# Low-part weight subtractions of units 13 to 15 moved from the GPSIMD stream to the Vector stream, with the edge-tile and edge-peak loops split to hold them

A Trainium2 kernel in raw Bass, reviewed for correctness before it was run.

## The reference

~~~python
import numpy as np
import jax
import jax.numpy as jnp
def _softmax(x, axis=-1):
    return jax.nn.softmax(x, axis=axis)
def _gelu(x):
    return jax.nn.gelu(x, approximate=True)
def _silu(x):
    return jax.nn.silu(x)
def _sigmoid(x):
    return jax.nn.sigmoid(x)
def _layernorm(x, axis=-1, eps=1e-05):
    m = jnp.mean(x, axis=axis, keepdims=True)
    v = jnp.var(x, axis=axis, keepdims=True)
    return (x - m) / jnp.sqrt(v + eps)
def _scatter_add(tgt, idx, src, axis=0):
    return tgt.at[idx].add(src)
def _segment_sum(src, seg, n):
    return jax.ops.segment_sum(src, seg, n)
kernel_name = 'mk_gnn_ffn_d1_gnn_r64_720781'
def setup_inputs(seed: int=0):
    np.random.seed(seed)
    _w = jnp.asarray
    def _rec_inputs():
        import jax
        import jax.numpy as jnp
        _gk = jax.random.key(seed)
        x = -0.0003929 + 0.9999 * jax.random.normal(jax.random.fold_in(_gk, 1), (256, 1024), jnp.float32)
        src = jax.random.randint(jax.random.fold_in(_gk, 2), (8192,), 0, 256, jnp.int32)
        dst = jnp.minimum((256 * jax.random.uniform(jax.random.fold_in(_gk, 3), (8192,)) ** 2.0).astype(jnp.int32), 16383)
        _o = jnp.argsort(dst, stable=True)
        src = src[_o]
        dst = dst[_o]
        return (x, src, dst)
    x, src, dst = _rec_inputs()
    def _L0_gnn_setup():
        import jax, jax.numpy as jnp
        import numpy as np
        NH, NO = (64, 192)
        N = NH + NO
        E_HH, E_OO, E_HO = (128, 640, 256)
        E = E_HH + E_OO + E_HO
        D = 1024
        key = jax.random.key(seed)
        ks = jax.random.split(key, 12)
        w = lambda k, s: jax.random.normal(k, s, jnp.float32) * 0.02
        return {'n_f': jax.random.normal(ks[0], (N, D), jnp.float32), 'W_hh': w(ks[1], (2 * D, D)), 'b_hh': jnp.zeros((D,), jnp.float32), 'W_oo': w(ks[2], (2 * D, D)), 'b_oo': jnp.zeros((D,), jnp.float32), 'W_ho': w(ks[3], (2 * D, D)), 'b_ho': jnp.zeros((D,), jnp.float32), 'W_a': w(ks[4], (D, 1)), 'b_a': jnp.zeros((1,), jnp.float32), 'W_hn': w(ks[5], (2 * D, D)), 'b_hn': jnp.zeros((D,), jnp.float32), 'W_on': w(ks[6], (2 * D, D)), 'b_on': jnp.zeros((D,), jnp.float32), 'edge_src': jax.random.randint(ks[7], (E,), 0, N, jnp.int32), 'edge_dst': jax.random.randint(ks[8], (E,), 0, N, jnp.int32)}
    _L0_gnn_all = _L0_gnn_setup()
    _L0_gnn_in = {k: v for k, v in _L0_gnn_all.items() if k in ('W_hh', 'b_hh', 'W_oo', 'b_oo', 'W_ho', 'b_ho', 'W_a', 'b_a', 'W_hn', 'b_hn', 'W_on', 'b_on')}
    del _L0_gnn_all
    def _L0_ffn_setup():
        import jax, jax.numpy as jnp
        import numpy as np
        TOP_K = 4
        key = jax.random.key(seed)
        ks = jax.random.split(key, 5)
        B, T, D = (2, 1024, 1024)
        P, PD = (256, 32)
        return {'x': jax.random.normal(ks[0], (B, T, D), dtype=jnp.float32), 'hasher_w': jax.random.normal(ks[1], (PD, D), dtype=jnp.float32) * 0.03, 'keys': jax.random.normal(ks[2], (P, PD), dtype=jnp.float32) * 0.1, 'values_down': jax.random.normal(ks[3], (P, D, PD), dtype=jnp.float32) * 0.01, 'values_up': jax.random.normal(ks[4], (P, PD, D), dtype=jnp.float32) * 0.01, 'scale': jnp.full((1,), 0.1, dtype=jnp.float32)}
    _L0_ffn_all = _L0_ffn_setup()
    _L0_ffn_in = {k: v for k, v in _L0_ffn_all.items() if k in ('hasher_w', 'keys', 'values_down', 'values_up', 'scale')}
    del _L0_ffn_all
    return {'x': x, 'src': src, 'dst': dst, 'L0_gnn_W_hh': _L0_gnn_in['W_hh'], 'L0_gnn_b_hh': _L0_gnn_in['b_hh'], 'L0_gnn_W_oo': _L0_gnn_in['W_oo'], 'L0_gnn_b_oo': _L0_gnn_in['b_oo'], 'L0_gnn_W_ho': _L0_gnn_in['W_ho'], 'L0_gnn_b_ho': _L0_gnn_in['b_ho'], 'L0_gnn_W_a': _L0_gnn_in['W_a'], 'L0_gnn_b_a': _L0_gnn_in['b_a'], 'L0_gnn_W_hn': _L0_gnn_in['W_hn'], 'L0_gnn_b_hn': _L0_gnn_in['b_hn'], 'L0_gnn_W_on': _L0_gnn_in['W_on'], 'L0_gnn_b_on': _L0_gnn_in['b_on'], 'L0_ffn_hasher_w': _L0_ffn_in['hasher_w'], 'L0_ffn_keys': _L0_ffn_in['keys'], 'L0_ffn_values_down': _L0_ffn_in['values_down'], 'L0_ffn_values_up': _L0_ffn_in['values_up'], 'L0_ffn_scale': _L0_ffn_in['scale']}
def reference(x, src, dst, L0_gnn_W_hh, L0_gnn_b_hh, L0_gnn_W_oo, L0_gnn_b_oo, L0_gnn_W_ho, L0_gnn_b_ho, L0_gnn_W_a, L0_gnn_b_a, L0_gnn_W_hn, L0_gnn_b_hn, L0_gnn_W_on, L0_gnn_b_on, L0_ffn_hasher_w, L0_ffn_keys, L0_ffn_values_down, L0_ffn_values_up, L0_ffn_scale):
    import jax
    import jax.numpy as jnp
    def _L0_gnn_ref(n_f, W_hh, b_hh, W_oo, b_oo, W_ho, b_ho, W_a, b_a, W_hn, b_hn, W_on, b_on, edge_src, edge_dst):
        import jax, jax.numpy as jnp
        import numpy as np
        NH, NO = (64, 192)
        N = NH + NO
        E_HH, E_OO, E_HO = (128, 640, 256)
        E = E_HH + E_OO + E_HO
        D = 1024
        feat = jnp.concatenate([n_f[edge_src], n_f[edge_dst]], axis=1)
        e_hh = jax.nn.relu(feat[:E_HH] @ W_hh + b_hh)
        e_oo = jax.nn.relu(feat[E_HH:E_HH + E_OO] @ W_oo + b_oo)
        e_ho = jax.nn.relu(feat[E_HH + E_OO:] @ W_ho + b_ho)
        e_f = jnp.concatenate([e_hh, e_oo, e_ho], axis=0)
        logit = (e_f @ W_a + b_a)[:, 0]
        m = jax.lax.stop_gradient(jax.ops.segment_max(logit, edge_dst, num_segments=N))
        ex = jnp.exp(logit - m[edge_dst])
        den = jax.ops.segment_sum(ex, edge_dst, num_segments=N)
        alpha = ex / den[edge_dst]
        z_f = jax.ops.segment_sum(alpha[:, None] * n_f[edge_src], edge_dst, num_segments=N)
        nf2 = jnp.concatenate([n_f, z_f], axis=1)
        h_new = jax.nn.relu(nf2[:NH] @ W_hn + b_hn)
        o_new = jax.nn.relu(nf2[NH:] @ W_on + b_on)
        return jnp.concatenate([h_new, o_new], axis=0)
    def _L0_ffn_ref(x, hasher_w, keys, values_down, values_up, scale):
        import jax, jax.numpy as jnp
        import numpy as np
        TOP_K = 4
        h = jnp.einsum('btd,pd->btp', x, hasher_w)
        sim = jnp.einsum('btp,np->btn', h, keys)
        vals, idx = jax.lax.top_k(sim, TOP_K)
        w = jax.nn.softmax(vals, axis=-1)
        out = jnp.zeros_like(x)
        for k in range(TOP_K):
            ik = idx[..., k]
            vd = values_down[ik]
            vu = values_up[ik]
            proj = jax.nn.silu(jnp.einsum('btd,btdp->btp', x, vd))
            o = jnp.einsum('btp,btpd->btd', proj, vu)
            out = out + o * w[..., k:k + 1]
        return x + out * scale
    x = x + _L0_gnn_ref(_layernorm(x, axis=-1), L0_gnn_W_hh, L0_gnn_b_hh, L0_gnn_W_oo, L0_gnn_b_oo, L0_gnn_W_ho, L0_gnn_b_ho, L0_gnn_W_a, L0_gnn_b_a, L0_gnn_W_hn, L0_gnn_b_hn, L0_gnn_W_on, L0_gnn_b_on, src, dst)
    x = x + _L0_ffn_ref(_layernorm(x, axis=-1)[None], L0_ffn_hasher_w, L0_ffn_keys, L0_ffn_values_down, L0_ffn_values_up, L0_ffn_scale)[0]
    return x
_drawn_inputs = setup_inputs
def setup_inputs(seed=0):
    import zlib
    import numpy as np
    out = dict(_drawn_inputs(seed))
    spreads = {'L0_gnn_b_hh': (0.0, 2.0),
     'L0_gnn_b_oo': (0.0, 2.0),
     'L0_gnn_b_ho': (0.0, 2.0),
     'L0_gnn_b_hn': (0.0, 0.1),
     'L0_gnn_b_on': (0.0, 0.1)}
    factors = {'L0_gnn_W_hh': 64.0,
     'L0_gnn_W_oo': 40.526,
     'L0_ffn_hasher_w': 8.0,
     'L0_ffn_keys': 8.0,
     'L0_ffn_values_down': 8.0,
     'L0_ffn_values_up': 8.0}
    for name, (base, spread) in spreads.items():
        noise = np.random.default_rng([zlib.crc32(name.encode()), seed]).standard_normal(out[name].shape)
        drawn = base * np.exp(spread * noise) if base else spread * noise
        out[name] = jnp.asarray(drawn.astype(out[name].dtype))
    for name, factor in factors.items():
        out[name] = (out[name] * factor).astype(out[name].dtype)
    return out
~~~

## The kernel before

This version passed the check below.

Parts that the change does not touch are left out, as marked.

~~~python
from contextlib import ExitStack
import concourse.bass as bass
from concourse import mybir
from concourse.alu_op_type import AluOpType as ALU
F32 = mybir.dt.float32
F32R = mybir.dt.float32r
BF16 = mybir.dt.bfloat16
F16 = mybir.dt.float16
I32 = mybir.dt.int32
U32 = mybir.dt.uint32
ACT = mybir.ActivationFunctionType
RMAX = bass.bass_isa.ReduceOp.max
P = 128
N = 256
NT = N // P
D = 1024
C = D // P
HALF = 512
NH = 64
PADN = N + 2 * NH
PADZ = N + NH
E = 8192
ET = E // P
FIRST_TILE = [0, 1, 6, ET]
BATCH = 2 * P
NB = E // BATCH
STACK_BASE = (64, 0, 128, 192)
STACK_HI = (0, 64, 0, 64)
SPANS = ((1,), (0,), (2,), (3,), (1, 0), (0, 2), (2, 3))
GROUP = 4
EG = ET // GROUP
OB = 8
HEAD_START = 4
POOL_TILES = 40
ACT_TILES = ET - POOL_TILES
ACT_HEAD = 8
XP = 256
PD = 32
TOPK = 4
GX = 16
NG = XP // GX
UNIT = 4096
WUNITS = 20
SLOT_W = WUNITS // 2
LAST = SLOT_W + NG
EPS = 1e-5
NEVER = -3.0e38
BLOCKS = GX * PD // P
def gnn_ffn(nc, x, src, dst, W_hh, b_hh, W_oo, b_oo, W_ho, b_ho, W_a, b_a, W_hn, b_hn, W_on, b_on,
            hasher_w, keys, values_down, values_up, scale, out):
    ctx = ExitStack()
    with ctx:
        def sb(name, shape, dt=F32, where=ctx):
            return where.enter_context(nc.sbuf_tensor(name, shape, dt))
        def sem(name):
            return ctx.enter_context(nc.semaphore(name))
        raw = sb("raw", [P, 2, UNIT])
        whi = sb("whi", [P, 2, UNIT], F32R)
        wlo = sb("wlo", [P, 2, UNIT], F32R)
        xt = sb("xt", [P, NT, D])
        wa_b = xt[:, 1, :]
        nf = sb("nf", [P, NT, D])
        nT_hi = sb("nT_hi", [P, C, PADN], F32R)
        nT_lo = sb("nT_lo", [P, C, PADN], F32R)
        iota = sb("iota", [P, N])
        iota16 = sb("iota16", [P, N], F16)
        node = sb("node", [P, 2])
        stack_neg = sb("stack_neg", [P, 4])
        spare = sb("spare", [P, 1])
        row_no = sb("row_no", [P, 1])
        ident = sb("ident", [P, P])
        sel = sb("sel", [5, 5, P], F32R)
        sel_ones = sb("sel_ones", [5, 1])
        bias_hi = sb("bias_hi", [5, D], F32R)
        bias_lo = sb("bias_lo", [5, D], F32R)
        segmax = sb("segmax", [P, N])
        segall = sb("segall", [P, N])
        logit = sb("logit", [P, ET])
        peak = sb("peak", [P, ET])
        ex = sb("ex", [P, ET])
        ex_16 = sb("ex_16", [P, ET], F16)
        ex_hi = sb("ex_hi", [P, ET])
        ex_lo = sb("ex_lo", [P, ET])
        idx_neg = sb("idx_neg", [P, 2, ET])
        idx_col = sb("idx_col", [P, 2, ET])
        scale_b = sb("scale_b", [P, 1])
        ba_b = sb("ba_b", [P, 1])
        stats = sb("stats", [P, NT, 2, 6])
        mv = sb("mv", [P, NT, 2])
        ln = sb("ln", [P, 5, NT])
        with ExitStack() as early:
            idx_rows = sb("idx_rows", [ET, 2, P], I32, early)
            idx_rowf = sb("idx_rowf", [ET, 2, P], F32, early)
            group_ends = sb("group_ends", [EG, 11], F32, early)
            bias = sb("bias", [5, D], F32, early)
        spans = sb("spans", [1, EG], I32)
        with ExitStack() as edge:
            tab_hi = sb("tab_hi", [P, NT, D], F32R, edge)
            tab_lo = sb("tab_lo", [P, NT, D], F32R, edge)
            tab_dst = sb("tab_dst", [P, 4, D], F32R, edge)
            onehot = sb("onehot", [P, 2, 6, BATCH], F32R, edge)
            node_gap = sb("node_gap", [P, 4, BATCH], F16, edge)
            idx_b = sb("idx_b", [P, 2, 2, BATCH], I32, edge)
# ... lines 104 to 112 left out
        keysT = sb("keysT", [PD, XP])
        with ExitStack() as late:
            pT = sb("pT", [P, NT, N], F32, late)
            rden = sb("rden", [P, N], F32, late)
            with ExitStack() as pairs:
                junk2 = sb("junk2", [P, 4, N], BF16, pairs)
                distance = sb("distance", [P, 4, N], F16, pairs)
# ... lines 120 to 138 left out
        ps = ctx.enter_context(nc.psum_tensor("ps", [P, 8 * HALF], F32))
# ... lines 140 to 180 left out
        segall_ready = sem("segall_ready")
        peak_done = sem("peak_done")
        diff_ready = sem("diff_ready")
        ex_ready = sem("ex_ready")
# ... lines 185 to 217 left out
        stored = sem("stored")
        def pair_of(i):
            return (3, 0, 1, 2, 3, 2)[i] if i < FIRST_TILE[2] else (i - FIRST_TILE[2]) % 4
        def rows(w, half, quarter):
# ... lines 222 to 241 left out
        def _(sp):
# ... lines 243 to 250 left out
                    sp.wait_ge(seg_done, ET)
                    sp.dma_start(xt[:, 1, :], x_v[:, 1, :]).then_inc(x_again, 16)
                    sp.dma_start(hash_w[:], hasher_w).then_inc(hash_loaded, 16)
                    sp.dma_start(keys_n[:], keys.rearrange("(t p) w -> p t w", p=P)).then_inc(hash_loaded, 16)
                dst_ap = raw[:, s, :].rearrange("p (c n) -> p c n", c=4)
                sp.dma_start(dst_ap, unit_source[u]).then_inc(loaded[s], 16)
            sp.wait_ge(lo_ready[0], 2 * SLOT_W)
            sp.dma_start(raw_down, down_v[:, 0:GX, :]).then_inc(loaded[0], 16)
            with sp.Fori(0, NG - 1) as g:
                sp.wait_ge(lo_ready[0], 2 * g + 2 * (SLOT_W + 1))
                sp.dma_start(raw_down, down_v[:, bass.ds((g + 1) * GX, GX), :]).then_inc(loaded[0], 16)
                sp.wait_ge(lo_ready[1], 2 * g + 2 * SLOT_W)
                sp.dma_start(raw_up[1], up_v[:, bass.ds(g * BLOCKS, BLOCKS), :]).then_inc(loaded[1], 16)
            sp.wait_ge(lo_ready[0], 2 * LAST)
            sp.dma_start(raw_up[0], up_v[:, (NG - 1) * BLOCKS:NG * BLOCKS, :]).then_inc(loaded[0], 16)
            out_v = out.rearrange("(t p) n -> p t n", p=P)
            for n in range(2 * NT):
                t, cols = n // 2, slice((n % 2) * HALF, (n % 2 + 1) * HALF)
                sp.wait_ge(out_ready, n + 1)
                sp.dma_start(out_v[:, t, cols], xt[:, t, cols]).then_inc(stored, 16)
            sp.wait_ge(stored, 16 * 2 * NT)
        @block.gpsimd
        def _(pool):
            def load_batch(b, s):
                pool.dma_start(idx_b[:, s, 0, :], src[bass.ds(b * BATCH, BATCH)].partition_broadcast(P))\
                    .then_inc(batch_loaded[s], 16)
                pool.dma_start(idx_b[:, s, 1, :], dst[bass.ds(b * BATCH, BATCH)].partition_broadcast(P))\
                    .then_inc(batch_loaded[s], 16)
            load_batch(0, 0)
            load_batch(1, 1)
            made = [0]
            def constant(ins):
                made[0] += 1
                ins.then_inc(consts, 1)
                pool.wait_ge(consts, made[0])
            nc.gpsimd.memset(ident[:], 0.0).then_inc(pool_chain, 1)
            nc.gpsimd.memset(sel_ones[:], 1.0).then_inc(pool_chain, 1)
            pool.wait_ge(pool_chain, 2)
            constant(nc.gpsimd.affine_select(out=ident[:], in_=ident[:], compare_op=ALU.not_equal, fill=1.0,
                                             base=0, pattern=[[-1, P]], channel_multiplier=1))
            for col, part, base in ((0, 0, NH), (0, NH, 0), (1, 0, P), (1, NH, P + NH)):
                constant(nc.gpsimd.iota(node[part:part + NH, col:col + 1], pattern=[[0, 1]], base=base,
                                        channel_multiplier=1, allow_small_or_imprecise_dtypes=True))
            constant(nc.gpsimd.iota(row_no[:], pattern=[[0, 1]], base=0, channel_multiplier=1,
                                    allow_small_or_imprecise_dtypes=True))
            constant(nc.gpsimd.affine_select(out=sel[:], in_=sel_ones[:].unsqueeze(2).to_broadcast([5, 5, P]),
                                             compare_op=ALU.is_equal, fill=0.0, base=0, pattern=[[-1, 5], [0, P]],
                                             channel_multiplier=1))
            for T in (nT_hi, nT_lo):
                for at in (0, 3 * NH):
                    constant(nc.gpsimd.memset(T[:, :, at:at + NH].bitcast(F32), 0.0))
            constant(nc.gpsimd.iota(iota[:], pattern=[[1, N]], base=0, channel_multiplier=0,
                                    allow_small_or_imprecise_dtypes=True))
            constant(nc.gpsimd.tensor_copy(iota16[:], iota[:]))
            constant(nc.gpsimd.memset(segmax[:], NEVER))
            for q, base in enumerate(STACK_BASE):
                for part in (0, NH):
                    constant(nc.gpsimd.iota(stack_neg[part:part + NH, q:q + 1], pattern=[[0, 1]], base=-base,
                                            channel_multiplier=-1, allow_small_or_imprecise_dtypes=True))
            with pool.Fori(1, NB // 2) as i:
                for s in range(2):
                    pool.wait_ge(onehot_ready, 2 * i - 1 + s)
                    pool.wait_ge(onehot_dst, 2 * i - 1 + s)
                    load_batch(2 * i + s, s)
            def pool_lo(s, n, parts=(0, 1), down=False):
                for j in parts:
                    pool.wait_ge(hi_ready[s], 2 * n + j + 1)
                    nc.gpsimd.tensor_tensor(half(wlo, s, j, down), half(raw, s, j, down),
                                            half(whi, s, j, down).bitcast(F32), ALU.subtract)\
                        .then_inc(lo_ready[s], 1)
            pool_lo(1, 6)
            pool.wait_ge(seg_done, ET)
            nc.gpsimd.partition_all_reduce(segall[:], segmax[:], P, RMAX).then_inc(segall_ready, 1)
            for i in range(POOL_TILES):
                if i == HEAD_START:
                    pool_lo(0, 7)
                    pool_lo(1, 7, parts=(0,))
                nc.gpsimd.tensor_scalar(oh_src[:, ACT_TILES + i, :], iota16[:],
                                        idx_col[:, 0, ACT_TILES + i:ACT_TILES + i + 1], None,
                                        ALU.is_equal).then_inc(src_pool, 1)
            pool_lo(1, 7, parts=(1,))
            nc.gpsimd.memset(ones[:], 1.0).then_inc(pool_chain, 1)
            pool.wait_ge(paired, ET)
            nc.gpsimd.memset(zT_hi[:, :, NH:2 * NH].bitcast(F32), 0.0).then_inc(z_zeroed, 1)
            nc.gpsimd.memset(zT_lo[:, :, NH:2 * NH].bitcast(F32), 0.0).then_inc(z_zeroed, 1)
            pool_lo(0, SLOT_W, down=True)
            pool_lo(0, SLOT_W + 1, parts=(0,), down=True)
        @block.scalar
        def _(act):
            act.dma_start(group_rows, dst.rearrange("(g n) -> g n", g=EG)).then_inc(group_loaded, 16)
            act.dma_start(idx_rows[:, 0, :], src.rearrange("(t p) -> t p", p=P)).then_inc(idx_loaded, 16)
            act.dma_start(idx_rows[:, 1, :], dst.rearrange("(t p) -> t p", p=P)).then_inc(idx_loaded, 16)
            def root(k, first, last):
                act.wait_ge(var_ready, k)
                nc.scalar.activation(ln[:, 1, first:last], ln[:, 0, first:last], ACT.Sqrt).then_inc(root_ready, 1)
            def turn_hi(k):
                for t in range(NT):
                    act.wait_ge(turned, NT * k + t + 1)
                    for to, at, w in token_columns(k, t):
                        last = nc.scalar.activation(nT_hi[:, :, to:to + w], turned_cn[k][t][:, :, at:at + w], ACT.Copy)
                    last.then_inc(turned_hi, 1)
            def hi(s, n, first=False, down=False, other=False, parts=(0, 1)):
                act.wait_ge(loaded[s], 16 * n + 16)
                for j in parts:
                    if not first:
                        act.wait_ge(used[s], 2 * n + (0 if other else j - 1))
                    nc.scalar.activation(half(whi, s, j, down), half(raw, s, j, down), ACT.Copy)\
                        .then_inc(hi_ready[s], 1)
            root(1, 0, NT)
            for q, b in enumerate((b_hh, b_oo, b_ho, b_hn, b_on)):
                act.dma_start(bias[q:q + 1, :], b.rearrange("(a n) -> a n", a=1)).then_inc(small_loaded, 16)
            act.dma_start(scale_b[:], scale.partition_broadcast(P)).then_inc(small_loaded, 16)
            act.dma_start(ba_b[:], b_a.partition_broadcast(P)).then_inc(edge_loaded, 16)
            act.wait_ge(norm_ready, NT)
            act.dma_start(wa_b, W_a.rearrange("n a -> (n a)").partition_broadcast(P)).then_inc(edge_loaded, 16)
            hi(0, 0, first=True)
            act.wait_ge(small_loaded, 16 * 6)
            nc.scalar.activation(bias_hi[:], bias[:], ACT.Copy).then_inc(bias_ready, 1)
            for h in range(2):
                act.wait_ge(feat_done, h + 1)
                nc.scalar.activation(feat_hi[:, C * h:C * h + C, :].rearrange("p c e -> p (c e)"),
                                     bank(4 + 2 * h, 2), ACT.Copy).then_inc(feathi_ready, 1)
            hi(1, 0, first=True)
            turn_hi(0)
            hi(0, 1)
            hi(1, 1)
            hi(0, 2)
            def stack_onehot(b, s):
                for q in range(4):
                    nc.scalar.activation(node_gap[:, q, :], idx_b[:, s, 1, :], ACT.Abs,
                                         bias=stack_neg[:, q:q + 1]).then_inc(gap_ready, 1)
                for q in range(4):
                    act.wait_ge(gap_ready, 4 * b + (q + 1))
                    last = nc.scalar.activation(onehot[:, s, 2 + q, :], node_gap[:, q, :], ACT.Relu,
                                                bias=1.0, scale=-1.0)
                last.then_inc(onehot_dst, 1)
            act.wait_ge(consts, 22)
            for b in range(2):
                act.wait_ge(batch_loaded[b], 32)
                if b:
                    act.wait_ge(onehot_dst, b)
                stack_onehot(b, b)
            def table_hi(k, h):
                for t in range(NT):
                    if t == 0:
                        act.wait_ge(table_done, 2 * (k - 1) + h + 1)
                    else:
                        act.wait_ge(used[1], 4 * k + 2 * h + 2)
                    act.wait_ge(gathered, FIRST_TILE[k])
                    if h == 0:
                        nc.scalar.activation(tab_hi[:, t, :], bank(2 * t, 2), ACT.Copy).then_inc(tabhi_ready, 1)
# ... lines 402 to 406 left out
            for k in (1, 2):
# ... lines 408 to 413 left out
                for b in range((FIRST_TILE[k] + 4) // 2, (min(FIRST_TILE[k + 1], 8) + 4) // 2):
# ... lines 415 to 417 left out
                    stack_onehot(b, b % 2)
            def next_onehots(it):
                for s in range(2):
                    act.wait_ge(batch_loaded[s], 32 * it + 128)
                    act.wait_ge(gathered, 4 * it + (2 * s + 10))
                    act.wait_ge(onehot_dst, 2 * it + (s + 6))
                    stack_onehot(2 * it + (s + 6), s)
            with act.Fori(0, 3) as it:
                next_onehots(it)
            hi(1, 6, parts=(0,))
            with act.Fori(3, 6) as it:
                next_onehots(it)
            hi(1, 6, parts=(1,))
            with act.Fori(6, ET // 4 - 3) as it:
                next_onehots(it)
            def measure(a, i, s):
                nc.scalar.activation(distance[:, s, :], iota16[:], ACT.Abs, bias=idx_neg[:, a, bass.ds(i, 1)])\
# ... lines 435 to 445 left out
            act.wait_ge(seg_done, ET)
            with act.Fori(0, ACT_HEAD // 4) as m:
                source_rows(m)
            hi(0, 7)
            hi(1, 7)
            with act.Fori(ACT_HEAD // 4, ACT_TILES // 4 - 1) as m:
                source_rows(m)
            act.wait_ge(diff_ready, 1)
# ... lines 454 to 472 left out
            destination_rows(1, 1)
            with act.Fori(1, ET // OB // 2) as m:
                for b in range(2):
                    destination_rows(2 * m + b, b)
            hi(0, 8, parts=(0,))
            act.wait_ge(paired, ET)
            nc.scalar.activation(pT[:], bank(4, 2).rearrange("p (t n) -> p t n", t=NT)[:, :, 0:N], ACT.Copy)\
                .then_inc(pT_ready, 1)
            hi(0, 8, parts=(1,))
            act.wait_ge(z_ready, 1)
            nc.scalar.activation(zT_hi[:, :, 0:NH], high_cn[:, :, 0:NH], ACT.Copy)
# ... lines 484 to 501 left out
            def gT_hi_part(g, to=gT_hi):
                act.wait_ge(gT_done, g + 1)
                nc.scalar.activation(to[:].rearrange("p b n -> p (b n)"), t_cols, ACT.Copy)\
                    .then_inc(gThi_ready, 1)
            hi(0, SLOT_W + 1, down=True, parts=(0,))
            silu(0)
            hi(0, SLOT_W + 1, down=True, parts=(1,))
            hi(1, SLOT_W)
            with act.Fori(1, NG - 1) as g:
                gT_hi_part(g - 1)
                silu(g)
# ... lines 513 to 519 left out
        def _(dve):
            links = [0]
            def link(ins):
                links[0] += 1
                ins.then_inc(chain, 1)
                dve.wait_ge(chain, links[0])
            def lo(s, n, down=False, parts=(0, 1)):
                for j in parts:
                    dve.wait_ge(hi_ready[s], 2 * n + (j + 1))
                    nc.vector.tensor_tensor(half(wlo, s, j, down), half(raw, s, j, down),
# ... lines 530 to 586 left out
            nc.vector.tensor_copy(idx_rowf[:], idx_rows[:]).then_inc(idx_float, 1)
            lo(0, 0)
            dve.wait_ge(bias_ready, 1)
            nc.vector.tensor_tensor(bias_lo[:], bias[:], bias_hi[:].bitcast(F32), ALU.subtract).then_inc(bias_ready, 1)
            for h in range(2):
                dve.wait_ge(feathi_ready, h + 1)
                both = slice(C * h, C * h + C)
                nc.vector.tensor_tensor(feat_lo[:, both, :].rearrange("p c e -> p (c e)"), bank(4 + 2 * h, 2),
                                        feat_hi[:, both, :].rearrange("p c e -> p (c e)").bitcast(F32),
                                        ALU.subtract).then_inc(featlo_ready, 1)
            lo(1, 0)
            turn_lo(0)
            dve.wait_ge(smallT, 1)
            nc.vector.tensor_copy(idx_col[:].rearrange("p a t -> p (a t)"), bank(4)[:, 0:2 * ET])
            nc.vector.tensor_scalar(idx_neg[:].rearrange("p a t -> p (a t)"), bank(4)[:, 0:2 * ET], -1.0, None,
                                    ALU.mult)
            nc.vector.tensor_copy(spans[:], bank(5)[0:1, 0:EG]).then_inc(small_ready, 1)
            lo(0, 1)
            lo(1, 1)
            lo(0, 2)
            def table_lo(k, h):
                for t in range(NT):
                    if h == 0:
                        dve.wait_ge(tabhi_ready, 6 * (k - 1) + t + 1)
                        nc.vector.tensor_tensor(tab_lo[:, t, :], bank(2 * t, 2), tab_hi[:, t, :].bitcast(F32),
                                                ALU.subtract).then_inc(tablo_ready, 1)
                    else:
                        for q in (2 * t, 2 * t + 1):
                            at = STACK_HI[q]
                            dve.wait_ge(tabhi_ready, 6 * (k - 1) + NT + q + 1)
                            nc.vector.tensor_tensor(tab_dst[NH - at:P - at, q, :], bank(4 + 2 * t, 2)[at:at + NH, :],
                                                    tab_dst[at:at + NH, q, :].bitcast(F32),
                                                    ALU.subtract).then_inc(tablo_ready, 1)
            def make_onehot(b, s, free=True):
                dve.wait_ge(batch_loaded[s], 32 * (b // 2 + 1))
                if free:
                    dve.wait_ge(gathered, 2 * b - 2)
                for j in range(NT):
                    last = nc.vector.tensor_scalar(onehot[:, s, j, :], idx_b[:, s, 0, :], node[:, j:j + 1], None,
                                                   ALU.is_equal)
                last.then_inc(onehot_ready, 1)
            def edge_tile(i, q):
                dve.wait_ge(gathered, i + 1)
                nc.vector.scalar_tensor_tensor(out=junk[:], in0=bank(2 * q, 2), scalar=0.0, in1=wa_b[:],
                                               op0=ALU.max, op1=ALU.mult,
                                               accum_out=logit[:, bass.ds(i, 1)]).then_inc(dot_done, 1)
                if not isinstance(i, int) or i:
                    dve.wait_ge(seg_done, i)
                nc.vector.tensor_scalar(pen[:], iota[:], idx_col[:, 1, bass.ds(i, 1)], NEVER,
                                        ALU.not_equal, ALU.mult).then_inc(pen_ready, 1)
                dve.wait_ge(pen_ready, i + 1)
                dve.wait_ge(dot_done, i + 1)
                nc.vector.scalar_tensor_tensor(out=segmax[:], in0=pen[:], scalar=logit[:, bass.ds(i, 1)],
                                               in1=segmax[:], op0=ALU.add, op1=ALU.max).then_inc(seg_done, 1)
            dve.wait_ge(consts, 14)
            make_onehot(0, 0, free=False)
            dve.wait_ge(feat_done, 2)
            make_onehot(1, 1, free=False)
            dve.wait_ge(small_ready, 1)
            dve.wait_ge(edge_loaded, 32)
            edge_tile(0, pair_of(0))
            for k in (1, 2):
                lo(1, 2 * k)
                lo(0, 2 * k + 1)
                table_lo(k, 0)
                lo(1, 2 * k + 1)
                lo(0, 2 * k + 2)
                table_lo(k, 1)
                for i in range(FIRST_TILE[k], min(FIRST_TILE[k + 1], 8)):
                    edge_tile(i, pair_of(i))
                    if i % 2 == 1:
                        make_onehot(i // 2 + 2, (i // 2) % 2)
            def loop_onehot(it, s):
                dve.wait_ge(batch_loaded[s], 32 * it + 128)
                dve.wait_ge(gathered, 4 * it + 2 * s + 10)
                for j in range(NT):
                    last = nc.vector.tensor_scalar(onehot[:, s, j, :], idx_b[:, s, 0, :], node[:, j:j + 1], None,
                                                   ALU.is_equal)
                last.then_inc(onehot_ready, 1)
            LOOPS = ET // 4 - 2
            with dve.Fori(0, LOOPS - 1) as it:
                for j in range(4):
                    edge_tile(4 * it + 8 + j, pair_of(8 + j))
                    if j % 2 == 1:
                        loop_onehot(it, j // 2)
            for i in range(ET - 4, ET):
                edge_tile(i, pair_of(i))
            dve.wait_ge(seg_done, ET)
            link(nc.vector.tensor_scalar(logit[:], logit[:], ba_b[:, 0:1], None, ALU.add))
            dve.wait_ge(segall_ready, 1)
            def edge_peak(i, s):
                nc.vector.scalar_tensor_tensor(out=junk2[:, s, :], in0=iota[:], scalar=idx_col[:, 1, bass.ds(i, 1)],
                                               in1=segall[:], op0=ALU.is_equal, op1=ALU.mult,
                                               accum_out=peak[:, bass.ds(i, 1)]).then_inc(peak_done, 1)
            for s in range(4):
                edge_peak(s, s)
            with dve.Fori(1, ET // 4) as i:
                for s in range(4):
                    dve.wait_ge(peak_done, 4 * i - 3 + s)
                    edge_peak(4 * i + s, s)
            dve.wait_ge(peak_done, ET)
            link(nc.vector.tensor_scalar(peak[:], peak[:], ba_b[:, 0:1], None, ALU.add))
            nc.vector.tensor_tensor(peak[:], logit[:], peak[:], ALU.subtract).then_inc(diff_ready, 1)
            dve.wait_ge(ex_ready, 2)
            link(nc.vector.tensor_copy(ex_hi[:], ex_16[:]))
            nc.vector.tensor_tensor(ex_lo[:], ex[:], ex_hi[:], ALU.subtract).then_inc(ex_split, 1)
            dve.wait_ge(ex_split, 1)
            def onehot_rows(i, s):
                for part, e in enumerate((ex_hi, ex_lo)):
                    last = nc.vector.tensor_scalar(oh_dst[:, s, part, :], iota16[:], idx_col[:, 1, bass.ds(i, 1)],
                                                   e[:, bass.ds(i, 1)], ALU.is_equal, ALU.mult)
                last.then_inc(oh_ready, 1)
            for s in range(OB - 1):
                onehot_rows(s, s)
            with dve.Fori(1, ET // OB) as i:
                for s in range(OB - 1):
                    dve.wait_ge(paired, OB * i + (s - OB + 1))
                    onehot_rows(OB * i + s, s)
            dve.wait_ge(den_ready, 1)
            link(nc.vector.tensor_scalar(rden[:], bank(6)[:, 0:N], 1e-30, None, ALU.max))
            link(nc.vector.reciprocal(rden[:], rden[:]))
            for t in range(NT):
                last = nc.vector.tensor_tensor(pT[:, t, :], pT[:, t, :], rden[:], ALU.mult)
            last.then_inc(pTn_ready, 1)
            dve.wait_ge(hash_turned, 1)
            nc.vector.tensor_copy(hashT[:].rearrange("p c w -> p (c w)"), bank(7)[:, 0:C * PD])
            nc.vector.tensor_copy(keysT[:], bank(7)[0:PD, XP:2 * XP]).then_inc(hash_ready, 1)
            lo(0, 8)
            dve.wait_ge(zhi_ready, 1)
            nc.vector.tensor_tensor(zT_lo[:, :, 0:NH], high_cn[:, :, 0:NH], zT_hi[:, :, 0:NH].bitcast(F32),
                                    ALU.subtract)
            nc.vector.tensor_tensor(zT_lo[:, :, 2 * NH:PADZ], high_cn[:, :, NH:N],
                                    zT_hi[:, :, 2 * NH:PADZ].bitcast(F32), ALU.subtract).then_inc(zlo_ready, 1)
            lo(1, 8)
            lo(0, 9)
            lo(1, 9)
            dve.wait_ge(x_again, 16)
            for t in range(NT):
                if t == 0:
                    dve.wait_ge(nodes_done, 1)
                else:
                    dve.wait_ge(used[1], 2 * SLOT_W)
                nc.vector.scalar_tensor_tensor(out=xt[:, t, :], in0=bank(2 * t, 2), scalar=0.0,
                                               in1=xt[:, t, :], op0=ALU.max, op1=ALU.add).then_inc(x2_ready, 1)
                dve.wait_ge(x2_ready, t + 1)
                layer_norm(2 + t, (t,))
            turn_lo(1)
            dve.wait_ge(hT_done, 1)
            nc.vector.tensor_copy(hT_sb[:], bank(1)[0:PD, 0:N]).then_inc(hT_copied, 1)
            dve.wait_ge(sim_done, 1)
            link(nc.vector.tensor_copy(sim[:], bank(2).rearrange("p (t n) -> p t n", t=NT)))
            for t in range(NT):
                last = nc.vector.max(top[:, t, :], sim[:, t, :])
            link(last)
            for t in range(NT):
                nc.vector.tensor_scalar(tope[:, t, TOPK:2 * TOPK], top[:, t, 0:TOPK], top[:, t, 0:1], None,
                                        ALU.subtract)
                last = nc.vector.max_index(topi[:, t, :], top[:, t, :], sim[:, t, :])
            last.then_inc(top_ready, 1)
            dve.wait_ge(top_ready, 1)
            link(nc.vector.tensor_copy(topf[:], topi[:]))
            dve.wait_ge(tope_ready, NT)
            link(nc.vector.reciprocal(tsum[:, :, 1], tsum[:, :, 0]))
            for t in range(NT):
                link(nc.vector.tensor_scalar(tope[:, t, 0:TOPK], tope[:, t, 0:TOPK], tsum[:, t, 1:2], None, ALU.mult))
                link(nc.vector.tensor_scalar(route[:, t, :], iota[:], topf[:, t, 0:1], tope[:, t, 0:1],
                                             ALU.is_equal, ALU.mult))
                for k in range(1, TOPK):
                    link(nc.vector.tensor_scalar(rtmp[:, t, :], iota[:], topf[:, t, k:k + 1], tope[:, t, k:k + 1],
                                                 ALU.is_equal, ALU.mult))
# ... lines 757 to 770 left out
            dve.wait_ge(lo_ready[0], 2 * (SLOT_W + 1) + 1)
            lo(0, SLOT_W + 1, down=True, parts=(1,))
            for t in range(NT):
                nc.vector.tensor_tensor(xt[:, t, :], xt[:, t, :], nf[:, t, :], ALU.add)
            lo(1, SLOT_W)
            with dve.Fori(1, NG - 1) as g:
                gT_lo_part(g - 1)
                weigh(g)
                lo(0, g + (SLOT_W + 1), down=True)
                lo(1, g + SLOT_W)
            gT_lo_part(NG - 2)
            weigh(NG - 1)
            lo(0, LAST)
            gT_lo_part(NG - 1, gT_last_lo, gT_last_hi)
            for n in range(2 * NT):
# ... lines 786 to 790 left out
        def _(pe):
# ... lines 792 to 827 left out
            w_lo = [wlo[:, s, :].rearrange("p (c n) -> p c n", c=4) for s in range(2)]
            def gather(q, s, odd, stacks=(0, 1, 2, 3), first=None):
                edges = slice(odd * P, (odd + 1) * P)
                for t in range(NT):
                    if first is not None:
                        pe.wait_ge(tablo_ready, 6 * (first - 1) + t + 1)
                    for h in range(2):
                        for part, tab in enumerate((tab_hi, tab_lo)):
# ... lines 836 to 838 left out
                for n in stacks:
                    if first is not None:
                        pe.wait_ge(tablo_ready, 6 * (first - 1) + NT + n + 1)
                    for h in range(2):
                        last = nc.tensor.matmul(bank(2 * q + h), onehot[:, s, 2 + n, edges],
# ... lines 844 to 901 left out
            for k in (1, 2):
# ... lines 903 to 907 left out
                for i in range(FIRST_TILE[k], min(FIRST_TILE[k + 1], 2 * GROUP)):
                    pe.wait_ge(onehot_ready, i // 2 + 1)
                    pe.wait_ge(onehot_dst, i // 2 + 1)
                    if i >= 4:
                        pe.wait_ge(dot_done, i - 1 if i == FIRST_TILE[2] - 1 else i - 3)
                    gather(pair_of(i), (i // 2) % 2, i % 2, first=k if i == FIRST_TILE[k] else None)
            def gather_group(it, stacks):
                for j in range(GROUP):
                    pe.wait_ge(onehot_ready, 2 * it + 5 + j // 2)
                    pe.wait_ge(onehot_dst, 2 * it + 5 + j // 2)
                    pe.wait_ge(dot_done, 4 * it + 5 + j)
                    gather(pair_of(2 * GROUP + j), j // 2, j % 2, stacks)
            with pe.Fori(0, EG - 2) as it:
                span = pe.value_load(spans[0:1, bass.ds(it + 2, 1)], min_val=0, max_val=9)
                for number, stacks in enumerate(SPANS):
                    with pe.If(span == number):
                        gather_group(it, stacks)
                with pe.If(span >= len(SPANS)):
                    gather_group(it, (0, 1, 2, 3))
            pe.wait_ge(dot_done, ET)
            sel_cols = sel[:].rearrange("q b n -> q (b n)")
            for t, first in enumerate((3 * P + NH, 4 * P)):
                for g in range(2):
                    add_bias(bank(2 * t + g), sel_cols[:, first:first + P], g)
            def new_nodes(aT_hi, aT_lo, columns, u, first_kind, stop=False, parts=(0, 1)):
                s = u % 2
                tiles = tuple(enumerate(columns[:1] if first_kind else columns[1:]))
# ... lines 935 to 942 left out
                if stop:
                    for t, at in tiles:
                        for j in parts:
                            if t == 0:
                                pe.wait_ge(lo_ready[s], 2 * (u // 2) + j + 1)
# ... lines 948 to 952 left out
                    return
                for j in parts:
                    pe.wait_ge(lo_ready[s], 2 * (u // 2) + j + 1)
                    for t, at in tiles:
# ... lines 957 to 962 left out
            new_nodes(nT_hi, nT_lo, own, 14, False)
            new_nodes(nT_hi, nT_lo, own, 15, False, parts=(0,))
            def pair(m, s, start=False, stop=False):
                if s == OB - 1:
# ... lines 967 to 977 left out
            for s in range(OB):
                pair(0, s, start=s == 0)
            with pe.Fori(1, ACT_TILES // OB) as m:
                pe.wait_ge(src_act, OB * m + OB)
                for s in range(OB):
                    pair(m, s)
            with pe.Fori(ACT_TILES // OB, ET // OB - 1) as m:
                pe.wait_ge(src_pool, OB * m + (OB - ACT_TILES))
                for s in range(OB):
# ... lines 987 to 1008 left out
            last.then_inc(z_ready, 1)
            new_nodes(nT_hi, nT_lo, own, 15, False, parts=(1,))
            pe.wait_ge(zlo_ready, 1)
            pe.wait_ge(z_zeroed, 2)
# ... lines 1013 to 1062 left out
            turn_group(0)
            with pe.Fori(1, NG - 1) as g:
                pe.wait_ge(silu_ready, g)
                down(g)
# ... lines 1067 to 1083 left out
_INS = ['x', 'src', 'dst', 'L0_gnn_W_hh', 'L0_gnn_b_hh', 'L0_gnn_W_oo', 'L0_gnn_b_oo', 'L0_gnn_W_ho', 'L0_gnn_b_ho',
        'L0_gnn_W_a', 'L0_gnn_b_a', 'L0_gnn_W_hn', 'L0_gnn_b_hn', 'L0_gnn_W_on', 'L0_gnn_b_on', 'L0_ffn_hasher_w',
        'L0_ffn_keys', 'L0_ffn_values_down', 'L0_ffn_values_up', 'L0_ffn_scale']
def kernel(**inputs):
    import numpy as _np
    import concourse.bacc as _bacc
    from concourse import mybir as _mybir
    from concourse.bass_utils import run_bass_kernel_spmd as _run
    nc = _bacc.Bacc("TRN2", target_bir_lowering=False, num_devices=1)
    arrays, args = {}, []
    for name in _INS:
        a = _np.ascontiguousarray(inputs[name])
        arrays[f"in_{name}_dram"] = a
        args.append(nc.dram_tensor(f"in_{name}_dram", a.shape, _mybir.dt.from_np(a.dtype), kind="ExternalInput").ap())
    out = nc.dram_tensor("out_0_dram", (N, D), _mybir.dt.float32, kind="ExternalOutput").ap()
# ... lines 1099 to 1102 left out
~~~

## The change

The change takes the subtractions `raw - whi` for weight units 13, 14 and 15 off GPSIMD, so that GPSIMD can start the all-reduce and the source one-hot rows at once after the edge phase. The Vector engine does them instead: the two halves of unit 13 between pieces of the edge-tile loop, unit 14 halfway through the edge-peak loop and unit 15 after it. The loops are cut in two or three with the same total range, and the waits on `hi_ready` and the increments of `lo_ready` stay the same.

~~~diff
--- before.py
+++ after.py
@@ -29,9 +29,8 @@
 SPANS = ((1,), (0,), (2,), (3,), (1, 0), (0, 2), (2, 3))
 GROUP = 4
 EG = ET // GROUP
 OB = 8
-HEAD_START = 4
 POOL_TILES = 40
 ACT_TILES = ET - POOL_TILES
 ACT_HEAD = 8
 XP = 256
@@ -317,19 +316,14 @@
                     pool.wait_ge(hi_ready[s], 2 * n + j + 1)
                     nc.gpsimd.tensor_tensor(half(wlo, s, j, down), half(raw, s, j, down),
                                             half(whi, s, j, down).bitcast(F32), ALU.subtract)\
                         .then_inc(lo_ready[s], 1)
-            pool_lo(1, 6)
             pool.wait_ge(seg_done, ET)
             nc.gpsimd.partition_all_reduce(segall[:], segmax[:], P, RMAX).then_inc(segall_ready, 1)
             for i in range(POOL_TILES):
-                if i == HEAD_START:
-                    pool_lo(0, 7)
-                    pool_lo(1, 7, parts=(0,))
                 nc.gpsimd.tensor_scalar(oh_src[:, ACT_TILES + i, :], iota16[:],
                                         idx_col[:, 0, ACT_TILES + i:ACT_TILES + i + 1], None,
                                         ALU.is_equal).then_inc(src_pool, 1)
-            pool_lo(1, 7, parts=(1,))
             nc.gpsimd.memset(ones[:], 1.0).then_inc(pool_chain, 1)
             pool.wait_ge(paired, ET)
             nc.gpsimd.memset(zT_hi[:, :, NH:2 * NH].bitcast(F32), 0.0).then_inc(z_zeroed, 1)
             nc.gpsimd.memset(zT_lo[:, :, NH:2 * NH].bitcast(F32), 0.0).then_inc(z_zeroed, 1)
@@ -663,13 +657,15 @@
                     last = nc.vector.tensor_scalar(onehot[:, s, j, :], idx_b[:, s, 0, :], node[:, j:j + 1], None,
                                                    ALU.is_equal)
                 last.then_inc(onehot_ready, 1)
             LOOPS = ET // 4 - 2
-            with dve.Fori(0, LOOPS - 1) as it:
-                for j in range(4):
-                    edge_tile(4 * it + 8 + j, pair_of(8 + j))
-                    if j % 2 == 1:
-                        loop_onehot(it, j // 2)
+            for first, last, parts in ((0, 5, (0,)), (5, 9, (1,)), (9, LOOPS - 1, ())):
+                with dve.Fori(first, last) as it:
+                    for j in range(4):
+                        edge_tile(4 * it + 8 + j, pair_of(8 + j))
+                        if j % 2 == 1:
+                            loop_onehot(it, j // 2)
+                lo(1, 6, parts=parts)
             for i in range(ET - 4, ET):
                 edge_tile(i, pair_of(i))
             dve.wait_ge(seg_done, ET)
             link(nc.vector.tensor_scalar(logit[:], logit[:], ba_b[:, 0:1], None, ALU.add))
@@ -679,12 +675,14 @@
                                                in1=segall[:], op0=ALU.is_equal, op1=ALU.mult,
                                                accum_out=peak[:, bass.ds(i, 1)]).then_inc(peak_done, 1)
             for s in range(4):
                 edge_peak(s, s)
-            with dve.Fori(1, ET // 4) as i:
-                for s in range(4):
-                    dve.wait_ge(peak_done, 4 * i - 3 + s)
-                    edge_peak(4 * i + s, s)
+            for first, last, unit in ((1, ET // 8, 0), (ET // 8, ET // 4, 1)):
+                with dve.Fori(first, last) as i:
+                    for s in range(4):
+                        dve.wait_ge(peak_done, 4 * i - 3 + s)
+                        edge_peak(4 * i + s, s)
+                lo(unit, 7)
             dve.wait_ge(peak_done, ET)
             link(nc.vector.tensor_scalar(peak[:], peak[:], ba_b[:, 0:1], None, ALU.add))
             nc.vector.tensor_tensor(peak[:], logit[:], peak[:], ALU.subtract).then_inc(diff_ready, 1)
             dve.wait_ge(ex_ready, 2)
~~~

## The check

The check is the build for the chip, then a run in the instruction-level simulator with its race detector on. The run must end, and the outputs must be finite and agree with the reference within bounds. The ways it can end:

A. it passes
B. a data race: two accesses to the same memory (SBUF, PSUM or DRAM) that nothing orders, a PSUM bank conflict among them
C. a semaphore race: a wait that different increments can meet, or an increment or clear that is not ordered with a wait and can change what the wait sees
D. deadlock or hang: instructions wait on each other for ever, whether the build finds the cycle, the simulator stops, or the run times out
E. NaN or inf turns up in an output or on the way
F. wrong values: finite, but they differ from the reference by more than the check allows
G. a read of memory that was never written or still holds another tile's data, or an access out of bounds
H. the build refuses the kernel: no space, an operand or instruction that the hardware rules do not allow, or a check of the builder such as low-precision accumulation
I. the chip stops the program with an error

## The review, before the run

**Trip counts.** `LOOPS = 64 // 4 - 2 = 14`. The old edge loop ran `it` from 0 to 12; the pieces are 0–4, 5–8 and 9–12. They cover tiles 8–59, and tiles 60–63 follow as before. `lo(1, 6, parts=())` emits nothing. The peak loop was 1–15; the pieces are 1–7 and 8–15. The second piece opens with a wait for `peak_done` 29, which is right for junk slot 0. The new names `first`, `last`, `parts` and `unit` clash with nothing shown: `loop_onehot` has its own `last`, and later uses in the Vector stream assign it first.

**`lo_ready` counts.** Vector now does slot 1 with n = 0–5, then 6, 7, 8, 9, and slot 0 with n = 0–6, then 7, 8, 9. Every half still adds one, in order. GPSIMD next touches slot 0 at n = 10, behind `hi_ready[0]` 21. That value needs unit 20 loaded, which needs `sp.wait_ge(lo_ready[0], 2 * SLOT_W)`. The hand-over between incrementing engines is ordered, and there are fewer such hand-overs than before.

**`wlo`, `whi` and `raw`.** `lo` waits for the same values as `pool_lo`, `2 * n + j + 1`. The `used[s]` wait in `hi` protects the old `wlo` half from PE, and ACT passes that order on through `hi_ready`. The next `hi(1, 7)` waits for `used[1]` 13 and 14. PE reaches those only after `lo_ready[1]` 13 and 14, so Vector has finished reading `whi`. SP reloads `raw` slot 1 only after both low halves. The reload may come earlier now, but both readers are done.

**Deadlock in the edge loop.** This place deserves the least trust, because Vector now waits on ACT inside the loop that feeds ACT.
- The first insertion follows tile 27. PE gathers tile 27 (`it = 4`, `j = 3`) after `onehot_dst` 14, which is batch 13. ACT makes batch 13 in `next_onehots(3)`, which comes after `hi(1, 6, parts=(0,))`.
- The second follows tile 43, which needs `onehot_dst` 22, or batch 21. ACT makes it at `it = 7`, after `hi(1, 6, parts=(1,))`.

ACT has passed both producers by then, and neither wait can close a cycle.

**Deadlock in the peak loop.** `lo(0, 7)` needs `hi(0, 7)`, which needs unit 14 loaded and `used[0]` 13 and 14 from unit 12. `lo(1, 7)` needs `hi(1, 7)`, unit 15 loaded and `used[1]` 14 from unit 13. PE runs units 12 and 13 after `dot_done` 64, with low parts Vector has already made. ACT comes to both `hi` calls before `act.wait_ge(diff_ready, 1)`. PE then waits at units 14 and 15 for Vector, and Vector needs nothing from PE beyond unit 13 there. The calls for units 12 and 13 are in left-out lines, so their place is inferred. The `seg_done` wait in SP, wherever it falls, is met before Vector starts the peaks.

**Order lost on GPSIMD.** Source rows 28–63 and `ones` formerly came behind extra `hi_ready` waits. They may reuse edge-phase memory. `pool.wait_ge(seg_done, ET)` remains and is enough: the last `seg_done` follows `gathered` 64, so PE is done with the tables and `onehot`; ACT's `node_gap` reads are ordered through `onehot_dst`; Vector's `junk` and `pen` are done. Rows 24–27 already relied on this wait alone. The `zT` memsets still follow `paired` 64.

**GPSIMD core order.** The Trainium skill's "GPSIMD Engine Reference" says consecutive Pool instructions are no barrier between cores. The row operations depend on no output of the all-reduce, so removing instructions between them matters to nothing.

**Numerics and build.** The subtraction has the same operands and dtypes as the existing Vector `lo` calls. No new memory or semaphore is added. `HEAD_START` has no visible use left.

Chances: A 93%, B 2%, C 1%, D 2%, E 0.3%, F 0.5%, G 0.3%, H 0.7%, I 0.2%.
Forecast: A

## The result

The version passed the check. It also gave the right result on a Trainium2 chip.

## An earlier try

An earlier version of this change failed with a semaphore race:

~~~text
SemaphoreRace: Pool (I-271) increments semaphore 112:lo_ready1 from 15 to 16 and is not ordered after PE (I-3428)'s wait for it >= 15, which can be met by DVE (I-1569) (incremented it to 15) and also by this update: on hardware the wait may pass after either.
~~~

From that version to this one:

~~~diff
--- before.py
+++ after.py
@@ -311,26 +311,24 @@
                     pool.wait_ge(onehot_ready, 2 * i - 1 + s)
                     pool.wait_ge(onehot_dst, 2 * i - 1 + s)
                     load_batch(2 * i + s, s)
             def pool_lo(s, n, parts=(0, 1), down=False):
                 for j in parts:
                     pool.wait_ge(hi_ready[s], 2 * n + j + 1)
                     nc.gpsimd.tensor_tensor(half(wlo, s, j, down), half(raw, s, j, down),
                                             half(whi, s, j, down).bitcast(F32), ALU.subtract)\
                         .then_inc(lo_ready[s], 1)
-            pool_lo(1, 6)
             pool.wait_ge(seg_done, ET)
             nc.gpsimd.partition_all_reduce(segall[:], segmax[:], P, RMAX).then_inc(segall_ready, 1)
             for i in range(POOL_TILES):
                 nc.gpsimd.tensor_scalar(oh_src[:, ACT_TILES + i, :], iota16[:],
                                         idx_col[:, 0, ACT_TILES + i:ACT_TILES + i + 1], None,
                                         ALU.is_equal).then_inc(src_pool, 1)
-            pool_lo(1, 7, parts=(1,))
             nc.gpsimd.memset(ones[:], 1.0).then_inc(pool_chain, 1)
             pool.wait_ge(paired, ET)
             nc.gpsimd.memset(zT_hi[:, :, NH:2 * NH].bitcast(F32), 0.0).then_inc(z_zeroed, 1)
             nc.gpsimd.memset(zT_lo[:, :, NH:2 * NH].bitcast(F32), 0.0).then_inc(z_zeroed, 1)
             pool_lo(0, SLOT_W, down=True)
             pool_lo(0, SLOT_W + 1, parts=(0,), down=True)
         @block.scalar
         def _(act):
             act.dma_start(group_rows, dst.rearrange("(g n) -> g n", g=EG)).then_inc(group_loaded, 16)
@@ -654,40 +652,42 @@
                         make_onehot(i // 2 + 2, (i // 2) % 2)
             def loop_onehot(it, s):
                 dve.wait_ge(batch_loaded[s], 32 * it + 128)
                 dve.wait_ge(gathered, 4 * it + 2 * s + 10)
                 for j in range(NT):
                     last = nc.vector.tensor_scalar(onehot[:, s, j, :], idx_b[:, s, 0, :], node[:, j:j + 1], None,
                                                    ALU.is_equal)
                 last.then_inc(onehot_ready, 1)
             LOOPS = ET // 4 - 2
-            with dve.Fori(0, LOOPS - 1) as it:
-                for j in range(4):
-                    edge_tile(4 * it + 8 + j, pair_of(8 + j))
-                    if j % 2 == 1:
-                        loop_onehot(it, j // 2)
+            for first, last, parts in ((0, 5, (0,)), (5, 9, (1,)), (9, LOOPS - 1, ())):
+                with dve.Fori(first, last) as it:
+                    for j in range(4):
+                        edge_tile(4 * it + 8 + j, pair_of(8 + j))
+                        if j % 2 == 1:
+                            loop_onehot(it, j // 2)
+                lo(1, 6, parts=parts)
             for i in range(ET - 4, ET):
                 edge_tile(i, pair_of(i))
             dve.wait_ge(seg_done, ET)
             link(nc.vector.tensor_scalar(logit[:], logit[:], ba_b[:, 0:1], None, ALU.add))
             dve.wait_ge(segall_ready, 1)
             def edge_peak(i, s):
                 nc.vector.scalar_tensor_tensor(out=junk2[:, s, :], in0=iota[:], scalar=idx_col[:, 1, bass.ds(i, 1)],
                                                in1=segall[:], op0=ALU.is_equal, op1=ALU.mult,
                                                accum_out=peak[:, bass.ds(i, 1)]).then_inc(peak_done, 1)
             for s in range(4):
                 edge_peak(s, s)
-            for first, last, unit, parts in ((1, ET // 8, 0, (0, 1)), (ET // 8, ET // 4, 1, (0,))):
+            for first, last, unit in ((1, ET // 8, 0), (ET // 8, ET // 4, 1)):
                 with dve.Fori(first, last) as i:
                     for s in range(4):
                         dve.wait_ge(peak_done, 4 * i - 3 + s)
                         edge_peak(4 * i + s, s)
-                lo(unit, 7, parts=parts)
+                lo(unit, 7)
             dve.wait_ge(peak_done, ET)
             link(nc.vector.tensor_scalar(peak[:], peak[:], ba_b[:, 0:1], None, ALU.add))
             nc.vector.tensor_tensor(peak[:], logit[:], peak[:], ALU.subtract).then_inc(diff_ready, 1)
             dve.wait_ge(ex_ready, 2)
             link(nc.vector.tensor_copy(ex_hi[:], ex_16[:]))
             nc.vector.tensor_tensor(ex_lo[:], ex[:], ex_hi[:], ALU.subtract).then_inc(ex_split, 1)
             dve.wait_ge(ex_split, 1)
             def onehot_rows(i, s):
                 for part, e in enumerate((ex_hi, ex_lo)):
~~~

## Which parts matter

Each of these was run through the same check:

- the change without its part at lines 33 to 33 (from `HEAD_START = 4`) of the kernel before: passed the check
- the change without its part at lines 321 to 321 (from `pool_lo(1, 6)`) of the kernel before: failed with a data race ("RaceCondition: Single-core race (core 0) / READ(raw) without proper synchronization with prior op WRITE(raw) that updates loaded1 to 128, but this READ only waited on loaded1 >= 112. The prior op is SDMA packets on HWDGE queue of SP (qSPDynamicHW) engines 0,1,2,3,4,5,6,7,8,9,10,11,12,13,14,15 (#17 on engine 0). / Prior Instruction I-83 :  SP DMACopy wait:S[lo_ready1]>=14 out=[dt.float32@raw_set+4096:[[8192, 128], [1, 4096]]] in=[dt.float32@in_L0_gnn_W_on_dram_set+4096:[[8192, 128], [1, 4096]]] queue=qSPDynamicHW mode=Copy oob_is_err=True cce_op=AluOpType")
- the change without its part at lines 683 to 686 (from `with dve.Fori(1, ET // 4) as i:`) of the kernel before: deadlocked ("DeadlockException: Deadlock detected! / simulate(): machine quiescent with 47 timeline(s) still parked — deadlock: /   core 0 I-268: parked on SemWait { wait: SyncWait { sync_type: semaphore, id: 158, ant_name: Some("paired"), wait_mode: sem_ge_imm, wait_value: Some(64), wait_reg: None }, receive_overhead_ns: 35 }")

## Why

The change moves increments of `lo_ready[s]` from one engine to another. The risky points are who produces each count, and whether the new producer can reach it.

**One producer for each stretch of counts.** Each half adds one to `lo_ready[s]`, and PE waits for `2 * (u // 2) + j + 1`. On slot 1, units 13 and 15 give counts 13 to 16. All four now come from Vector, in program order, after Vector's own count 12.

The earlier try shows the slip. Vector did `lo(unit, 7, parts=parts)` with half 0 of unit 15, and Pool kept `pool_lo(1, 7, parts=(1,))`. The tool reported Pool's increment from 15 to 16 as not ordered after PE's wait for 15. That call's own wait was for `hi_ready[1]` 16. ACT's `hi(1, 7)` gives that once `used[1]` is 14, which says nothing of half 0's subtraction. If Pool went first, 15 would mean that half 1 was ready, and PE could read half 0 of `wlo` too early. In the kernel before, both halves were Pool's; now both are Vector's.

**The old producer must go.** With `pool_lo(1, 6)` kept, the run failed with a data race on `raw`. The two engines then make four increments where two are meant. Pool's call stands after its batch loop, whose last trip waits for `onehot_ready` 30; Vector gives that in its trip 11, after both its halves of unit 13. Those two halves bring the count to 14. That meets SP's printed wait `S[lo_ready1]>=14`, and SP may reload slot 1 before Pool's late subtractions have read it. The message matches: a read that waited on `loaded1` 112 against the write that updates it to 128. It does not name the reader; the order of the code points to Pool's call.

**The new producer must exist.** With the peak loop left unsplit, nobody makes the low parts of units 14 and 15, and the run deadlocked. In PE's code, `new_nodes(nT_hi, nT_lo, own, 14, False)` stands before the first `pair`, and it waits for `lo_ready[0]` 15. The next increment in Vector's code is `lo(0, 8)`. It stands after `dve.wait_ge(paired, OB * i + (s - OB + 1))`, which asks for `paired` 1 on its first pass. So PE waits for Vector and Vector waits for PE. The message shows a wait for `paired` at 64, one of 47 parked timelines.

**Waiting on ACT inside the edge loop.** `hi(1, 6, parts=(0,))` follows ACT trips 0–2, whose highest wait on PE is `gathered` 20. PE reaches that with `dot_done` 16 and `onehot_ready` 10, which Vector has given after its trips 0 and 1. Vector waits for `hi_ready[1]` 13 only after trip 4. For half 1, ACT trips 3–5 need `gathered` 32, so `dot_done` 28 and `onehot_ready` 16, both given by the end of Vector's trip 4; Vector waits after trip 8. Had half 0 been put before the loop, Vector would stop at `onehot_ready` 6 and `dot_done` 8, PE at trip 1 and Pool for batch 8 would want `onehot_ready` 7, and ACT would stay at `batch_loaded[0]` 160 in its trip 1 (not run).

**GPSIMD order.** The removed calls also delayed the later one-hot rows. `pool.wait_ge(seg_done, ET)` still stands before all of them.

**Not settled.** The removals of the `HEAD_START` block and of `pool_lo(1, 7, parts=(1,))`, and the split of the edge loop, were not run with that part alone left out. The earlier try differs from this version in two moves; its message concerns unit 15, so whether unit 13 had to move as well is not shown. Keeping `HEAD_START` passed, so that deletion is tidying. Nothing shown says whether the change is faster.

## On a chip

The version also gave the right result on a Trainium2 chip, so little is left open beyond other timings: one right result does not try every interleaving, and the claim that all are safe rests on the waits in the code and the race detector. Vector's two-input subtractions can block GPSIMD work that reads SBUF, as the Trainium skill's "SBUF — State Buffer" page states; that affects time, and no timing is shown.

## The review in hindsight

The review was right. The step that decided it was the `lo_ready` count: "Every half still adds one, in order", with Vector as the only producer on slot 1. The earlier try failed just there, on a unit whose two halves came from two engines. The deadlock sums for tiles 27 and 43 are also correct.

It left one thing unstated. For the hand-over to GPSIMD on slot 0 it says "The hand-over between incrementing engines is ordered" and argues that Pool's count 21 comes after count 20, which is right. The tool's complaint in the earlier try is worded as order after PE's wait. On that side stands `act.wait_ge(used[s], 2 * n + (0 if other else j - 1))`, which for n = 10, called with `other=True`, asks for `used[0]` of at least 20; the call itself is in left-out lines.

It gave least trust to the edge-loop waits. The earlier try and two of the three runs with a part left out point instead at who makes each `lo_ready` count, and that place deserved at least as much doubt.

## What to carry to other kernels

When work that increments a counted semaphore moves to another engine, list for every count the one engine that produces it, and check that the old increment is gone and the new one exists: here a doubled producer gave a data race and a missing one a deadlock. Do not split neighbouring counts between two engines where a consumer waits for the first count alone, unless the second's increment is ordered after the first's, or after the consumer's wait for the first; the earlier try failed on counts 15 and 16. If the new engine waits inside a loop that also feeds the producer, work out the trip by which that producer can have run.
